# A change to a kernel

A Trainium2 kernel in raw Bass. Each change is traced through the code before it is run; then its result is given, and at the end why.

## The inputs

From the reference program:

~~~python
kernel_name = 'mk_decoder_postln_d1_seqx_r4_3c1b0a'
~~~

The reference program's inputs, by name, type and shape:

~~~text
x: float32 [16, 256, 256]
ctx_1024: float32 [16, 256, 256]
L0_attn_Wq: float32 [256, 256]
L0_attn_bq: float32 [256]
L0_attn_Wk: float32 [256, 256]
L0_attn_bk: float32 [256]
L0_attn_Wv: float32 [256, 256]
L0_attn_bv: float32 [256]
L0_attn_Wo: float32 [256, 256]
L0_attn_bo: float32 [256]
L0_xattn_in_proj_w: float32 [768, 256]
L0_xattn_in_proj_b: float32 [768]
L0_xattn_out_proj_w: float32 [256, 256]
L0_xattn_out_proj_b: float32 [256]
L0_ffn_router_weight: float32 [32, 256]
L0_ffn_router_bias: float32 [32]
L0_ffn_gate_w: float32 [32, 128, 256]
L0_ffn_up_w: float32 [32, 128, 256]
L0_ffn_down_w: float32 [32, 256, 128]
L0_ffn_shared_gate_w: float32 [256, 256]
L0_ffn_shared_up_w: float32 [256, 256]
L0_ffn_shared_down_w: float32 [256, 256]
~~~

## The kernel

This version passes the check below. Parts that the changes do not touch are left out, as marked.

~~~python
import numpy as np
import concourse.bass as bass
from concourse import mybir
from contextlib import ExitStack
P = 128
D = 256
DK = D // P
S = 256
T = S // P
H, HD = 16, 16
CH = 64
NP = H // 2
E, EI = 32, 128
GRP, GE = 4, E // 4
TOPK, TOPG = 4, 2
SH = 256
ROUTE_SCALE = 2.5
LN_EPS = 1e-5
BIG = 1e30
RW = D + 2
UNROLL = 8
ROWS = 16
YS = 4
FT = 2
STEPS = 12
VW = 2 * 2 * HD
SEMAPHORES = (
    "a_gb", "a_hg", "a_k", "a_norm", "a_num", "a_pTa", "a_pTb", "a_pr", "a_prT", "a_q", "a_sc", "a_sha", "a_shb",
    "a_tanh", "a_v", "a_vo", "a_x1", "a_x1T", "a_x2", "a_x2T", "a_xbT", "a_yb", "a_z", "g_frs", "g_iota", "g_pow1",
    "g_pow2", "g_row", "g_rs1", "g_rs2", "g_xc", "g_xc2", "ld_base", "ld_cT", "ld_const", "ld_qk", "ld_vo", "ld_w",
# ... lines 31 to 39 stand in the diff
    n = nseq * S
    blocks = (n * TOPK + E * (P - 1)) // P
    return n, P + n, blocks
def constants(nseq):
    n, region, blocks = shapes(nseq)
    p = np.arange(P)
    table = -(-blocks // UNROLL) * UNROLL
    parts = [
        np.eye(P),
        (p[:, None] < p[None, :]),
        np.ones((P, P)),
        (p[:, None] // HD % 2 == np.arange(2)[None]),
        np.concatenate([((np.arange(38)[None] - 6) % 8 // 2 == 0) & (p[:, None] // CH == (a + np.arange(38)[None]) % 2)
                        for a in range(2)], axis=1),
        np.concatenate([p[:, None] == 32 * q + np.arange(P)[None] // HD for q in range(4)], axis=1),
        np.tile(np.arange(E) * region + P + 1.0, (P, 1)),
        (p[:, None] <= np.arange(E)[None]),
        np.tile(np.arange(table), (P, 1)),
        p[:, None],
        n * TOPK + np.arange(blocks)[None, :] * P + p[:, None],
    ]
    at, out = 0, {}
    for name, a in zip(("ident", "before", "ones", "headmask", "denmask", "spread", "region", "upto", "blockno", "part", "nowhere"), parts):
        out[name] = (at, a.shape[1])
        at += a.shape[1]
    return out, np.concatenate([a.astype(np.float32) for a in parts], axis=1)
def build(nc, d, out):
    F32, I32 = mybir.dt.float32, mybir.dt.int32
    ALU, ACT, AX = mybir.AluOpType, mybir.ActivationFunctionType, mybir.AxisListType
    nseq = d["x"].shape[0]
    N, REGION, BLOCKS = shapes(nseq)
    CC, _ = constants(nseq)
    TABLE = CC["blockno"][1]
    TILES = N // P
    routed = nc.dram_tensor("routed", (E * REGION, RW), F32).ap()
    y = nc.dram_tensor("y", (TOPK * N + BLOCKS * P, D), F32).ap()
    base = nc.dram_tensor("base", (N, D), F32).ap()
    ctx = ExitStack()
    with ctx:
        def sb(name, shape, dt=F32):
            return ctx.enter_context(nc.sbuf_tensor(f"{name}_tile", shape, dt))
# ... lines 81 to 83 left out
        bank = [banks[:, b, :] for b in range(8)]
# ... lines 85 to 97 left out
        w_flat = w_expert[:, :, :].rearrange("p e n -> p (e n)")
        w_attn = w_flat[:, E * 3 * D - DK * 4 * D:].rearrange("p (k j n) -> p k j n", k=DK, j=4)
        bo_rows = w_flat[0:1, DK * 3 * P:DK * 3 * P + 2 * D].rearrange("p (j n) -> p j n", j=2)
        rep = w_flat[:, 0:DK * 3 * P].rearrange("p (k j n) -> p k j n", k=DK, j=3)
# ... lines 102 to 157 left out
        ve2 = [sa(f"ve2{u}", [P, T]) for u in range(2)]
        rs2 = sa("rs2", [P, T])
        x2 = [sa(f"x2{u}", [P, T, D]) for u in range(2)]
        x2T = sa("x2T", [P, DK, S])
        hs = sa("hs", [P, DK, S])
        acc_sb = sa("acc_sb", [P, T, D])
        row = sa("row", [P, TOPK, T, RW])
        sc = sa("sc", [P, T, E])
        sfc = sa("sfc", [P, T, E])
        g8 = sa("g8", [P, T, GRP, 8])
        gs = sa("gs", [P, T, GRP + 6])
        gm = sa("gm", [P, T, 8])
        gv = sa("gv", [P, T, 8])
        gr = sa("gr", [P, T, GRP + 6])
        gsel = sa("gsel", [P, T, GRP])
        tmp = sa("tmp", [P, T, E + 4])
        em = sa("em", [P, T, 8])
        ev = sa("ev", [P, T, 8])
        er = sa("er", [P, T, E + 4])
        msel = sa("msel", [P, T, E])
        wsum = sa("wsum", [P, T])
        wraw = sa("wraw", [P, T, E])
        mine = sa("mine", [P, T, TOPK, E])
        key = sa("key", [P, T, E])
        slot = sa("slot", [P, T, 8])
        idx = sa("idx", [P, T, TOPK], I32)
        ctx_a.close()
        past = sb("past", [E, TABLE])
        tab = sb("tab", [1, 4, TABLE])
        tab_i = sb("tab_i", [1, 2, TABLE], I32)
        onehot = sb("onehot", [E, TABLE])
        away = sb("away", [P, BLOCKS], I32)
# ... lines 190 to 198 stand in the diff
        base_sb = sb("base_sb", [P, TILES, D])
        f4 = [w_flat[:, u * TOPK * FT * D:(u + 1) * TOPK * FT * D].rearrange("p (k t d) -> p k t d", k=TOPK, t=FT)
              for u in range(STEPS)]
        fst = [sb(f"fst{u}", [P, FT, 6]) for u in range(STEPS)]
        fag = [sb(f"fag{u}", [P, FT, 2]) for u in range(STEPS)]
        fve = [sb(f"fve{u}", [P, FT]) for u in range(STEPS)]
        frs = [sb(f"frs{u}", [P, FT]) for u in range(STEPS)]
        fnmr = [sb(f"fnmr{u}", [P, FT]) for u in range(STEPS)]
        SEM = {name: sem(name) for name in SEMAPHORES}
        def after(e, semaphore, value):
            if value > 0:
                e.wait_ge(semaphore, value)
        class Own:
            def __init__(self, e, name):
                self.e, self.name, self.n = e, name, 0
            def __call__(self, ins):
                self.n += 1
                ins.then_inc(SEM[self.name], 1)
                self.e.wait_ge(SEM[self.name], self.n)
        def number(turn, u):
            return turn * UNROLL + u
        def values(engine, row, n):
            _, v = nc.values_load_multi_w_load_instructions(
                tab_i[0:1, row, n:n + UNROLL], engines=[engine], min_val=0, max_val=(E * REGION - P, (E - 1) * 3 * D)[row],
                skip_runtime_bounds_check_because="the table is clamped to the experts and their regions for any counts")
            return {n + u: v[u] for u in range(UNROLL)}
        blk = ctx.enter_context(nc.Block())
        def live(i):
            return 0 <= i < nseq
        def transpose(e, o, i):
            return e.transpose(o, i, ident)
        def pe_setup(e):
# ... lines 231 to 241 left out
            e.wait_ge(SEM["v_rep"], 1)
# ... lines 243 to 258 left out
        def pe_z(e, i):
            e.wait_ge(SEM["ld_xT"], 16 * (i + 1))
            after(e, SEM["a_pTb"], i - 1)
            after(e, SEM["v_key"], i - 3)
            after(e, SEM["v_mx"], i)
# ... lines 264 to 268 left out
        def pe_vo(e, i):
# ... lines 270 to 273 left out
            after(e, SEM["v_o"], i - 1)
# ... lines 275 to 295 left out
        def pe_av1(e, i):
            e.wait_ge(SEM["a_prT"], i + 1)
            e.wait_ge(SEM["a_vo"], i + 1)
            after(e, SEM["v_shb"], i)
# ... lines 300 to 304 left out
        def pe_x1T(e, i):
            e.wait_ge(SEM["a_x1"], i + 1)
            after(e, SEM["v_ve1"], min(i + 1, nseq))
# ... lines 308 to 311 left out
        def pe_k(e, i):
            e.wait_ge(SEM["ld_cT"], 16 * (i + 1))
            after(e, SEM["v_shb"], i)
# ... lines 315 to 339 left out
        def pe_scores2(e, i):
# ... lines 341 to 345 left out
            after(e, SEM["v_hs"], i - 2)
# ... lines 347 to 356 left out
        def pe_pTa(e, i):
            e.wait_ge(SEM["a_sha"], i + 1)
            after(e, SEM["v_shb"], min(i + 1, nseq))
# ... lines 360 to 364 left out
        def pe_pTb(e, i):
# ... lines 366 to 368 left out
            after(e, SEM["v_key"], i - 2)
            after(e, SEM["v_mx"], min(i + 2, nseq))
# ... lines 371 to 403 left out
        def pe_spread(e, i):
            e.wait_ge(SEM["v_rden"], i + 1)
            after(e, SEM["v_rden"], min(i + 1, nseq))
# ... lines 407 to 414 left out
        def pe_out2(e, i):
            e.wait_ge(SEM["v_o"], i + 1)
            after(e, SEM["v_h1"], i - 1)
            after(e, SEM["v_ve2"], i)
# ... lines 419 to 423 left out
        def pe_x2T(e, i):
            e.wait_ge(SEM["a_x2"], i + 1)
            after(e, SEM["a_sc"], i)
            after(e, SEM["v_o"], min(i + 2, nseq))
# ... lines 428 to 441 left out
        def pe_gate(e, i):
            e.wait_ge(SEM["a_x2T"], i + 1)
            e.wait_ge(SEM["ld_w"], 16 * 3)
            after(e, SEM["v_h1"], i)
            after(e, SEM["v_ve2"], min(i + 2, nseq))
# ... lines 447 to 451 left out
        def pe_up(e, i):
# ... lines 453 to 455 left out
            after(e, SEM["v_hs"], i)
# ... lines 457 to 461 left out
        def pe_shared_out(e, i):
            e.wait_ge(SEM["v_hs"], i + 1)
            after(e, SEM["a_num"], min(i + 3, nseq))
            after(e, SEM["a_q"], min(i + 4, nseq))
            after(e, SEM["a_vo"], min(i + 5, nseq))
            after(e, SEM["v_acc"], i)
            for t in range(T):
                for k in range(DK):
                    m = e.matmul(bank[0][:, t * D:(t + 1) * D], hs[:, k, t * P:(t + 1) * P], w_shared_out[:, k, :],
                                 start=k == 0, stop=k == DK - 1)
            m.then_inc(SEM["p_shout"], 1)
        def pe_rank(e, i):
            e.wait_ge(SEM["v_msel"], i + 1)
            after(e, SEM["a_pTb"], min(i + 3, nseq))
            after(e, SEM["v_key"], i)
            f = lambda a: a[:, :, :].rearrange("p t x -> p (t x)")
            e.matmul(bank[1][:, 0:T * E], c("before"), f(msel), start=True, stop=False)
            m = e.matmul(bank[1][:, 0:T * E], c("ones"), f(macc), start=False, stop=True)
            m.then_inc(SEM["p_rank"], 1)
        def pe_tables(e):
            e.wait_ge(SEM["v_key"], nseq)
            e.wait_ge(SEM["v_acc"], nseq)
            e.matmul(bank[7][0:E, 0:1], macc[:, 0, :], c("ones")[:, 0:1], start=True, stop=True)\
                .then_inc(SEM["p_tab"], 1)
            e.wait_ge(SEM["v_nblk"], 1)
            e.matmul(bank[7][0:E, 1:2], c("upto", E), nblk[:, :], start=True, stop=True).then_inc(SEM["p_tab"], 1)
            e.wait_ge(SEM["v_onehot"], 1)
            e.matmul(bank[5][0:1, 0:TABLE], counts[:, :], onehot[:, :], start=True, stop=True)
            e.matmul(bank[6][0:1, 0:TABLE], c("ones", E)[:, 0:1], past[:, :], start=True, stop=True)
            e.matmul(bank[6][0:1, TABLE:2 * TABLE], nblk[:, :], past[:, :], start=True, stop=True)\
                .then_inc(SEM["p_tab"], 1)
            e.wait_ge(SEM["v_adr"], 1)
            e.matmul(bank[5][:, 0:BLOCKS], c("ones", 1), tab[:, 3, 0:BLOCKS], start=True, stop=True)\
                .then_inc(SEM["p_tab"], 1)
# ... lines 496 to 510 stand in the diff
                                 xbT[u % 2][:, k * P:(k + 1) * P], start=k == 0, stop=k == DK - 1)
            m.then_inc(SEM["p_gu"], 1)
# ... lines 513 to 520 stand in the diff
            return a.rearrange("p t d -> p (t d)")
        def part(g, k):
            return flat(f4[g % STEPS][:, k, 0:OUTS[g][1], :])
        def base_rows(g):
            j, n = OUTS[g]
            return flat(base_sb[:, j:j + n, :])
        def sum_rows(g):
            return bank[g % 8][:, 0:OUTS[g][1] * D]
        def sync_out(e):
            for a in range(YS):
                e.wait_ge(SEM[f"st_y{a}"], 16 * ((BLOCKS - 1 - a) // YS + 1))
            for g, (j, n) in enumerate(OUTS):
                u = g % STEPS
                after(e, SEM[f"st_out{u}"], 16 * (g // STEPS))
                e.dma_start(f4[u][:, :, 0:n, :],
                            y[0:TOPK * N, :].rearrange("(k p j) d -> p k j d", k=TOPK, p=P)[:, :, j:j + n, :])\
                    .then_inc(SEM[f"ld_f{u}"], 16)
        def pe_out(e):
            def bases(g):
                e.matmul(sum_rows(g), ident, base_rows(g), start=True, stop=False)
            e.wait_ge(SEM["ld_base"], 16)
            e.wait_ge(SEM["a_xbT"], BLOCKS)
            bases(0)
            bases(1)
            e.wait_ge(SEM["v_hb"], BLOCKS)
            bases(2)
            bases(3)
            bases(4)
            bases(5)
            e.wait_ge(SEM["a_yb"], BLOCKS)
            bases(6)
            bases(7)
            for g in range(len(OUTS)):
                e.wait_ge(SEM[f"ld_f{g % STEPS}"], 16 * (g // STEPS + 1))
                after(e, SEM["v_sum"], g - 7)
# ... lines 556 to 558 left out
        def vec_out(e, ch):
            def sums(g):
# ... lines 561 to 565 left out
                e.tensor_tensor(part(g, 3), sum_rows(g), part(g, 3), ALU.add).then_inc(SEM["v_sum"], 1)
                e.wait_ge(SEM["v_sum"], g + 1)
# ... lines 568 to 573 left out
                e.tensor_scalar(fve[u][:, 0:n], fag[u][:, 0:n, 1], LN_EPS, None, ALU.add).then_inc(SEM["v_fve"], 1)
            def means(g):
                u, n = g % STEPS, OUTS[g][1]
                e.wait_ge(SEM["g_frs"], g + 1)
                e.scalar_tensor_tensor(fnmr[u][:, 0:n], fag[u][:, 0:n, 0], -1.0, frs[u][:, 0:n], ALU.mult, ALU.mult)\
                    .then_inc(SEM["v_nmr"], 1)
# ... lines 580 to 584 left out
        def pool_out(e):
            for g, (j, n) in enumerate(OUTS):
                u = g % STEPS
                e.wait_ge(SEM["v_fve"], g + 1)
                e.tensor_tensor(frs[u][:, 0:n], fve[u][:, 0:n], fhalf[:, 0:n], ALU.pow).then_inc(SEM["g_frs"], 1)
        def act_out(e):
            for g, (j, n) in enumerate(OUTS):
                u = g % STEPS
                e.wait_ge(SEM["v_nmr"], g + 1)
                for t in range(n):
                    m = e.activation(f4[u][:, 0, t, :], f4[u][:, 3, t, :], ACT.Identity, scale=frs[u][:, t:t + 1],
# ... lines 596 to 603 left out
        def _(e):
            pe_setup(e)
            e.wait_ge(SEM["v_setup"], 1)
            for t in range(nseq + 5):
# ... lines 608 to 613 left out
                if live(t):
                    if t == 0:
                        e.wait_ge(SEM["v_setup"], 2)
# ... lines 617 to 635 left out
                if live(t):
                    if t == 0:
                        e.wait_ge(SEM["v_setup"], 3)
# ... lines 639 to 659 left out
            e.wait_ge(SEM["v_tab"], 1)
# ... lines 661 to 666 left out
            for n in range(BLOCKS):
                b, u = n // UNROLL, n % UNROLL
                left = BLOCKS - n
                if n % UNROLL == UNROLL // 2 and left > UNROLL // 2:
                    w.update(values(mybir.EngineType.PE, 1, n + UNROLL // 2))
                if left > 3:
                    pe_xbT(e, b, u + 3)
                if left > 2:
                    pe_gu(e, b, u + 2)
                pe_down(e, b, u, w.pop(n))
# ... lines 677 to 685 left out
        def act_k(e, i):
            e.wait_ge(SEM["p_k"], i + 1)
            e.wait_ge(SEM["v_bk"], 1)
            after(e, SEM["p_s2"], i)
            for k in range(DK):
                for hh in range(2):
                    places = slice(0, 4, 3) if hh == 0 else slice(1, 3)
                    m = e.activation(
                        kM[:, k, :, :, :].rearrange("p (t a) h c -> p t (a h) c", a=2)[:, :, places, :],
                        bank[2][:, k * S:(k + 1) * S].rearrange("p (t a c) -> p t a c", a=2, c=CH),
                        ACT.Identity, scale=c("headmask")[:, hh:hh + 1], bias=bk_masked[:, k, hh:hh + 1])
# ... lines 697 to 709 left out
        def act_vo(e, i):
            e.wait_ge(SEM["p_vo"], i + 1)
            e.wait_ge(SEM["v_r"], i + 1)
# ... lines 713 to 716 left out
        def act_tanh(e, i):
            e.wait_ge(SEM["p_s1"], i + 1)
            e.wait_ge(SEM["v_r"], i + 1)
            after(e, SEM["a_pr"], i)
            after(e, SEM["v_mx"], i)
            for t in range(T):
                e.activation(t12[:, 0, t, :], bank[1][:, t * S:(t + 1) * S], ACT.Tanh, scale=0.5, bias=r_half[:, t:t + 1])
                m = e.activation(t12[:, 1, t, :], bank[1][:, t * S:(t + 1) * S], ACT.Tanh, bias=r_sb[:, t:t + 1])
            m.then_inc(SEM["a_tanh"], 1)
        def act_pr(e, i):
            e.wait_ge(SEM["v_mx"], i + 1)
            after(e, SEM["p_prT"], i)
            after(e, SEM["v_ve1"], i)
            for t in range(T):
                m = e.activation(pr[:, t, :], t12[:, 0, t, :], ACT.Exp, scale=0.1, bias=nmx[:, t:t + 1],
# ... lines 732 to 753 left out
        def act_sha(e, i):
            e.wait_ge(SEM["v_sha"], i + 1)
            f = sha[:, :, :].rearrange("p j x -> p (j x)")
            e.activation(f, f, ACT.Exp, scale=HD ** -0.5).then_inc(SEM["a_sha"], 1)
        def act_shb(e, i):
            e.wait_ge(SEM["v_shb"], i + 1)
            f = shb[:, :, :].rearrange("p j x -> p (j x)")
            e.activation(f, f, ACT.Exp, scale=HD ** -0.5).then_inc(SEM["a_shb"], 1)
# ... lines 762 to 769 left out
        def act_num(e, i):
            e.wait_ge(SEM["p_av2"], i + 1)
            after(e, SEM["p_out2"], i)
            after(e, SEM["v_o"], i)
            copy(e, num[:, :, :].rearrange("p a b -> p (a b)"), bank[0][:, :], "a_num")
        def act_norm1(e, i):
            e.wait_ge(SEM["g_rs1"], i + 1)
            after(e, SEM["g_xc2"], i)
            after(e, SEM["p_x1T"], i)
            for t in range(T):
                m = e.activation(x1[:, t, :], xc[:, t, :], ACT.Identity, scale=rs1[:, t:t + 1],
                                 bias=nmr1[:, t:t + 1])
            m.then_inc(SEM["a_x1"], 1)
        def act_norm2(e, i):
            e.wait_ge(SEM["g_rs2"], i + 1)
            after(e, SEM["g_row"], i - 1)
            after(e, SEM["p_x2T"], i - 1)
            after(e, SEM["v_acc"], i - 1)
            for t in range(T):
                m = e.activation(x2[i % 2][:, t, :], xc2[i % 2][:, t, :], ACT.Identity, scale=rs2[:, t:t + 1],
                                 bias=nmr2[:, t:t + 1])
            m.then_inc(SEM["a_x2"], 1)
        def act_sc(e, i):
            e.wait_ge(SEM["p_router"], i + 1)
            after(e, SEM["v_msel"], i)
            after(e, SEM["v_route"], i)
            e.activation(sc[:, :, :].rearrange("p a b -> p (a b)"), bank[7][:, 0:T * E], ACT.Tanh, scale=0.5)\
                .then_inc(SEM["a_sc"], 1)
        def act_gates(e, i):
            e.wait_ge(SEM["p_sg"], i + 1)
            after(e, SEM["p_shout"], i)
            after(e, SEM["v_h1"], i)
            after(e, SEM["v_hs"], i)
            e.activation(hs[:, :, :].rearrange("p a b -> p (a b)"), bank[6][:, :], ACT.Tanh, scale=0.5)\
                .then_inc(SEM["a_hg"], 1)
# ... lines 805 to 817 stand in the diff
            after(e, SEM[f"st_y{n % YS}"], 16 * (n // YS))
            e.activation(yb[n % YS][:, :], bank[6 + u % 2][:, 0:D], ACT.Copy, scale=rowsb[n % ROWS][:, D:D + 1])\
                .then_inc(SEM["a_yb"], 1)
        @blk.scalar
        def _(e):
            e.wait_ge(SEM["v_setup"], 1)
            for t in range(nseq + 5):
                if live(t - 3):
                    act_x2T(e, t - 3)
                if live(t):
                    act_z(e, t)
                if live(t):
                    act_vo(e, t)
                if live(t):
                    act_tanh(e, t)
                if live(t - 1):
                    act_sha(e, t - 1)
                if live(t - 3):
                    act_sc(e, t - 3)
                if live(t - 1):
                    act_shb(e, t - 1)
                if live(t):
                    act_pr(e, t)
                if live(t - 3):
                    act_gates(e, t - 3)
                if live(t):
                    act_prT(e, t)
                if live(t - 1):
                    act_pTa(e, t - 1)
                if live(t - 1):
                    act_pTb(e, t - 1)
                if live(t):
                    act_k(e, t)
# ... lines 851 to 862 left out
            e.wait_ge(SEM["v_tab"], 1)
# ... lines 864 to 868 left out
            for n in range(BLOCKS):
                b, u = n // UNROLL, n % UNROLL
                left = BLOCKS - n
                if left > 3:
                    act_xbT(e, b, u + 3)
                if left > 2:
# ... lines 875 to 877 left out
        def vec_r(e, i, ch):
# ... lines 879 to 881 left out
            after(e, SEM["v_mx"], i)
# ... lines 883 to 886 left out
            e.tensor_scalar(r_half[:, :], r_sb[:, :], 0.5, None, ALU.mult)
            e.tensor_scalar(r_neg[:, :], r_sb[:, :], -1.0, None, ALU.mult).then_inc(SEM["v_r"], 1)
        def vec_th(e, i, ch):
# ... lines 890 to 896 left out
            ch(e.scalar_tensor_tensor(f(t1), f(t2), 1.5, f(t1), ALU.mult, ALU.add))
            ch(e.tensor_reduce(mx[:, :], t1, AX.X, ALU.max))
            e.tensor_scalar(nmx[:, :], mx[:, :], -0.1, None, ALU.mult).then_inc(SEM["v_mx"], 1)
        def stats(e, ch, stats, aggr, neg, ve, told, src):
# ... lines 901 to 906 left out
            e.tensor_scalar(neg[:, :], aggr[:, :, 0], -1.0, None, ALU.mult)
            e.tensor_scalar(ve[:, :], aggr[:, :, 1], LN_EPS, None, ALU.add).then_inc(SEM[told], 1)
        def vec_x1(e, i, ch):
# ... lines 910 to 915 left out
            for t in range(T):
                m = e.scalar_tensor_tensor(xc[:, t, :], bank[5][:, t * D:(t + 1) * D], den[:, t:t + 1],
                                           xc[:, t, :], ALU.mult, ALU.add)
            ch(m)
            stats(e, ch, st1, ag1, neg1, ve1, "v_ve1", xc)
        def vec_mxa(e, i, ch):
            e.wait_ge(SEM["p_s2"], i + 1)
            m = e.tensor_reduce(mxa[:, :, :], banks[:, 2:6, 0:4 * CH].rearrange("p j (a b) -> p j a b", b=CH), AX.X, ALU.max)
            m.then_inc(SEM["v_mxa"], 1)
        def vec_sha(e, i, ch):
            e.wait_ge(SEM["v_mxa"], i + 1)
# ... lines 927 to 933 left out
            m.then_inc(SEM["v_sha"], 1)
        def vec_mxb(e, i, ch):
            e.wait_ge(SEM["p_s2"], i + 1)
            m = e.tensor_reduce(mxb[i % 2][:, :, :], banks[:, 2:6, 4 * CH:8 * CH].rearrange("p j (a b) -> p j a b", b=CH), AX.X, ALU.max)
            m.then_inc(SEM["v_mxb"], 1)
        def vec_shb(e, i, ch):
            e.wait_ge(SEM["v_mxb"], i + 1)
# ... lines 941 to 947 left out
            m.then_inc(SEM["v_shb"], 1)
        def vec_rden(e, i, ch):
            e.wait_ge(SEM["p_den"], i + 1)
            after(e, SEM["p_spread"], i - 1)
            e.reciprocal(rden[i % 2][:, :], bank[7][:, 0:P]).then_inc(SEM["v_rden"], 1)
        def vec_o(e, i, ch):
# ... lines 954 to 956 left out
            e.tensor_tensor(f, bank[7][:, :], f, ALU.mult).then_inc(SEM["v_o"], 1)
        def vec_x2(e, i, ch):
# ... lines 959 to 964 left out
            stats(e, ch, st2, ag2, neg2[i % 2], ve2[i % 2], "v_ve2", xc2[i % 2])
        def vec_route(e, i, ch):
            e.wait_ge(SEM["a_sc"], i + 1)
            after(e, SEM["v_msel"], i)
            ch(e.tensor_scalar(sc[:, :, :], sc[:, :, :], 0.5, 0.5, ALU.mult, ALU.add))
# ... lines 970 to 984 left out
            for t in range(T):
                m = e.tensor_tensor(tmp[:, t, 0:E].rearrange("p (a b) -> p a b", a=GRP),
                                    sfc[:, t, :].rearrange("p (a b) -> p a b", a=GRP),
                                    gsel[:, t, :].rearrange("p (a b) -> p a b", b=1).to_broadcast([P, GRP, GE]),
                                    ALU.mult)
# ... lines 990 to 997 left out
            m.then_inc(SEM["v_route"], 1)
        def vec_choice(e, i, ch):
            e.wait_ge(SEM["v_route"], i + 1)
            after(e, SEM["p_rank"], i)
            after(e, SEM["v_key"], i)
# ... lines 1003 to 1005 left out
            ch(e.tensor_tensor(wraw[:, :, :], sc[:, :, :], msel[:, :, :], ALU.mult))
# ... lines 1007 to 1009 left out
            for t in range(T):
                m = e.tensor_scalar(wraw[:, t, :], wraw[:, t, :], wsum[:, t:t + 1], 0.5 * ROUTE_SCALE,
                                    ALU.mult, ALU.mult)
            m.then_inc(SEM["v_msel"], 1)
        def vec_hs1(e, i, ch):
            e.wait_ge(SEM["a_hg"], i + 1)
            f = hs[:, :, :].rearrange("p a b -> p (a b)")
            e.scalar_tensor_tensor(f, f, 1.0, bank[6][:, :], ALU.add, ALU.mult).then_inc(SEM["v_h1"], 1)
        def vec_hs2(e, i, ch):
            e.wait_ge(SEM["p_su"], i + 1)
            e.wait_ge(SEM["v_h1"], i + 1)
            f = hs[:, :, :].rearrange("p a b -> p (a b)")
            e.tensor_tensor(f, f, bank[3][:, :], ALU.mult).then_inc(SEM["v_hs"], 1)
        def vec_key(e, i, ch):
# ... lines 1024 to 1028 left out
            ch(e.tensor_tensor(key[:, :, :], key[:, :, :], msel[:, :, :], ALU.mult))
# ... lines 1030 to 1036 left out
            ch(e.tensor_tensor(mine[:, :, :, :], mine[:, :, :, :],
                               wraw[:, :, :].rearrange("p t (k x) -> p t k x", k=1).to_broadcast([P, T, TOPK, E]),
                               ALU.mult))
# ... lines 1040 to 1042 left out
            e.tensor_scalar(idx[:, :, :], slot[:, :, 0:TOPK], -1.0, None, ALU.add).then_inc(SEM["v_idx1"], 1)
            e.tensor_scalar(row[:, :, :, D + 1].bitcast(I32), row[:, :, :, D + 1].bitcast(I32), float(T), None, ALU.add)
            e.tensor_reduce(row[:, :, :, D].rearrange("p k t -> p t k"), mine[:, :, :, :], AX.X, ALU.add)\
                .then_inc(SEM["v_key"], 1)
        def vec_acc(e, i, ch):
            e.wait_ge(SEM["p_shout"], i + 1)
            e.wait_ge(SEM["a_x2"], i + 1)
            after(e, SEM["st_base"], 16 * i)
            for t in range(T):
                m = e.scalar_tensor_tensor(acc_sb[:, t, :], bank[0][:, t * D:(t + 1) * D], 0.5, x2[i % 2][:, t, :],
                                           ALU.mult, ALU.add)
            m.then_inc(SEM["v_acc"], 1)
        def vec_tables(e, ch):
            e.wait_ge(SEM["p_tab"], 1)
            ch(e.tensor_copy(counts[:, :], bank[7][0:E, 0:1]))
            ch(e.tensor_scalar(cnt_i[:, :], counts[:, :], float(P - 1), None, ALU.add))
            ch(e.tensor_scalar(cnt_i[:, :], cnt_i[:, :], 7, None, ALU.logical_shift_right))
            e.tensor_copy(nblk[:, :], cnt_i[:, :]).then_inc(SEM["v_nblk"], 1)
            e.wait_ge(SEM["p_tab"], 2)
            ch(e.tensor_copy(upto[:, :], bank[7][0:E, 1:2]))
            e.tensor_tensor(start[:, :], upto[:, :], nblk[:, :], ALU.subtract)
            ch(e.tensor_scalar(past[:, :], c("blockno", E), upto[:, 0:1], None, ALU.is_ge))
            e.scalar_tensor_tensor(onehot[:, :], c("blockno", E), start[:, 0:1], past[:, :], ALU.is_ge, ALU.subtract)\
                .then_inc(SEM["v_onehot"], 1)
            e.wait_ge(SEM["p_tab"], 3)
            ch(e.tensor_tensor(tab[:, 0, :], c("blockno", 1), bank[6][0:1, TABLE:2 * TABLE], ALU.subtract))
            e.tensor_scalar(tab[:, 1, :], bank[6][0:1, 0:TABLE], float(E - 1), None, ALU.min)
            ch(e.tensor_scalar(tab[:, 2, :], bank[5][0:1, 0:TABLE], float(-P), None, ALU.add))
            e.scalar_tensor_tensor(tab[:, 3, :], tab[:, 0, :], float(P), tab[:, 2, :], ALU.mult, ALU.subtract)
            ch(e.scalar_tensor_tensor(tab[:, 0, :], tab[:, 0, :], float(P), tab[:, 2, :], ALU.mult, ALU.min))
            ch(e.scalar_tensor_tensor(tab[:, 0, :], tab[:, 1, :], float(REGION), tab[:, 0, :], ALU.mult, ALU.add))
            e.tensor_scalar(tab_i[:, 0, :], tab[:, 0, :], float(P), None, ALU.add).then_inc(SEM["v_adr"], 1)
            e.tensor_scalar(tab_i[:, 1, :], tab[:, 1, :], float(3 * D), None, ALU.mult).then_inc(SEM["v_tab"], 1)
            e.wait_ge(SEM["p_tab"], 4)
            ch(e.scalar_tensor_tensor(away[:, :], bank[5][:, 0:BLOCKS], c("part")[:, 0:1], c("nowhere"),
                                      ALU.is_gt, ALU.mult))
# ... lines 1079 to 1099 stand in the diff
            e.memset(half_neg[:, :], -0.5).then_inc(SEM["v_const"], 1)
            e.memset(zrow[:, :], 0.0).then_inc(SEM["v_zrow"], 1)
            e.wait_ge(SEM["v_zrow"], 1)
            e.wait_ge(SEM["ld_qk"], 16 * 2)
            for k in range(DK):
                for j, b in enumerate((b_attn[:, k, 0:1], b_attn[:, k, 2:3], b_attn[:, k, 3:4])):
                    m = e.tensor_scalar(rep[:, k, j, :], zrow[:, 0:P], b, None, ALU.add)
            m.then_inc(SEM["v_rep"], 1)
            e.wait_ge(SEM["p_setup"], 1)
            e.tensor_copy(g_qk[:, :, :].rearrange("p a b -> p (a b)"), bank[3][:, :])
            e.tensor_copy(g_vo[:, :, D], bank[4][:, DK:2 * DK])
            e.tensor_copy(g_bias[:, :, :], bank[4][:, 0:4].rearrange("p (j k) -> p k j", j=2)).then_inc(SEM["v_setup"], 1)
            e.wait_ge(SEM["p_setup"], 2)
            e.tensor_copy(g_vo[:, :, 0:D], bank[5][:, :].rearrange("p (a b) -> p a b", a=DK))
            e.tensor_copy(c_bqbk[:, :], bank[6][:, 0:1]).then_inc(SEM["v_setup"], 1)
            e.memset(fhalf[:, :], -0.5)
            e.memset(gs[:, :, :], -BIG)
            e.memset(gv[:, :, :], -BIG)
            e.memset(tmp[:, :, :], -BIG)
            e.memset(ev[:, :, :], -BIG)
            e.memset(vM[:, :, :, :], 0.0)
            ch(e.memset(macc[:, :, :], 0.0))
            e.wait_ge(SEM["g_iota"], 1)
            ch(e.tensor_copy(row[:, :, :, D + 1].bitcast(I32), dest_id[:, :, :]))
            e.wait_ge(SEM["ld_const"], 16 * 5)
            for k in range(DK):
                for hh in range(2):
                    m = e.tensor_scalar(bk_masked[:, k, hh:hh + 1], c("headmask")[:, hh:hh + 1], b_cross[:, k, 1:2], None,
                                        ALU.mult)
            m.then_inc(SEM["v_bk"], 1)
            for t in range(nseq + 5):
                if live(t - 1):
# ... lines 1132 to 1140 left out
                if live(t):
                    vec_th(e, t, ch)
                    if t == 0:
                        e.wait_ge(SEM["p_setup"], 3)
                        e.tensor_copy(c_out[:, :, :].rearrange("p a b -> p (a b)"), bank[6][:, :])\
                            .then_inc(SEM["v_setup"], 1)
                if live(t - 4):
                    vec_acc(e, t - 4, ch)
                if live(t - 3):
                    vec_route(e, t - 3, ch)
                if live(t):
                    vec_x1(e, t, ch)
                if live(t - 3):
                    vec_choice(e, t - 3, ch)
                if live(t - 1):
                    vec_rden(e, t - 1, ch)
                if live(t - 3):
                    vec_hs1(e, t - 3, ch)
                if live(t - 3):
                    vec_hs2(e, t - 3, ch)
                if live(t - 1):
                    vec_o(e, t - 1, ch)
                if live(t - 3):
                    vec_key(e, t - 3, ch)
                if live(t - 1):
                    vec_x2(e, t - 1, ch)
            vec_tables(e, ch)
            e.wait_ge(SEM["v_tab"], 1)
            e.wait_ge(SEM["ld_we"], 16 * nseq)
            w = values(mybir.EngineType.DVE, 1, 0)
            for n in range(WG):
                vec_wgu(e, 0, n, w.pop(n))
            for n in range(2):
                vec_idx(e, n)
            vec_hb(e, 0, 0)
            for n in range(BLOCKS):
                b, u = n // UNROLL, n % UNROLL
# ... lines 1178 to 1187 stand in the diff
        def pool_xc(e, i):
            e.wait_ge(SEM["ld_x"], 16 * (i + 1))
            after(e, SEM["a_x1"], i)
            after(e, SEM["g_rs1"], i)
            after(e, SEM["v_ve1"], i)
            for t in range(T):
                m = e.tensor_tensor(xc[:, t, :], x_sb[:, t, :], c_out[:, 0, :], ALU.add)
            m.then_inc(SEM["g_xc"], 1)
        def pool_rs1(e, i):
            e.wait_ge(SEM["v_ve1"], i + 1)
            after(e, SEM["a_x1"], i)
            e.tensor_tensor(rs1[:, :], ve1[:, :], half_neg[:, :], ALU.pow).then_inc(SEM["g_pow1"], 1)
            e.wait_ge(SEM["g_pow1"], i + 1)
            e.tensor_tensor(nmr1[:, :], neg1[:, :], rs1[:, :], ALU.mult).then_inc(SEM["g_rs1"], 1)
        def pool_rs2(e, i):
            e.wait_ge(SEM["v_ve2"], i + 1)
            after(e, SEM["a_x2"], i)
            e.tensor_tensor(rs2[:, :], ve2[i % 2][:, :], half_neg[:, :], ALU.pow).then_inc(SEM["g_pow2"], 1)
            e.wait_ge(SEM["g_pow2"], i + 1)
            e.tensor_tensor(nmr2[:, :], neg2[i % 2][:, :], rs2[:, :], ALU.mult).then_inc(SEM["g_rs2"], 1)
        def pool_row(e, i):
            e.wait_ge(SEM["a_x2"], i + 1)
            after(e, SEM["st_rowa"], 16 * TOPK * i)
            after(e, SEM["st_rowb"], 16 * TOPK * i)
            for k in range(TOPK):
                m = e.tensor_copy(row[:, k, :, 0:D], x2[i % 2][:, :, :])
            m.then_inc(SEM["g_row"], 1)
        def pool_xc2(e, i):
            e.wait_ge(SEM["a_x1"], i + 1)
            after(e, SEM["a_x2"], i - 1)
            after(e, SEM["g_rs2"], i - 1)
            after(e, SEM["v_ve2"], i - 1)
            for t in range(T):
                m = e.tensor_tensor(xc2[i % 2][:, t, :], x1[:, t, :], c_out[:, 1, :], ALU.add)
            m.then_inc(SEM["g_xc2"], 1)
        def pool_scattera(e, i):
            e.wait_ge(SEM["v_key"], i + 1)
            after(e, SEM["p_s2"], min(i + 4, nseq))
            for k in range(TOPK):
                e.indirect_dma_start(routed, bass.IndirectOffsetOnAxis(ap=idx[:, 0, k:k + 1], axis=0),
                                     row[:, k, 0, :], None).then_inc(SEM["st_rowa"], 16)
        def pool_scatterb(e, i):
            e.wait_ge(SEM["v_key"], i + 1)
            after(e, SEM["p_s2"], min(i + 4, nseq))
            for k in range(TOPK):
                e.indirect_dma_start(routed, bass.IndirectOffsetOnAxis(ap=idx[:, 1, k:k + 1], axis=0),
                                     row[:, k, 1, :], None).then_inc(SEM["st_rowb"], 16)
        @blk.gpsimd
        def _(e):
            e.iota(dest_id[:, :, :], [[N, TOPK], [1, T]], base=-T, channel_multiplier=TILES).then_inc(SEM["g_iota"], 1)
            e.wait_ge(SEM["v_setup"], 3)
            e.wait_ge(SEM["v_const"], 1)
            for t in range(nseq + 5):
                if live(t):
                    pool_xc(e, t)
                if live(t - 3):
                    pool_rs2(e, t - 3)
                if live(t - 4):
                    pool_scattera(e, t - 4)
                if live(t - 1):
                    pool_xc2(e, t - 1)
                if live(t - 4):
                    pool_scatterb(e, t - 4)
                if live(t):
                    pool_rs1(e, t)
                if live(t - 3):
# ... lines 1254 to 1260 stand in the diff
        @blk.sync
        def _(e):
            def load_xT(e, i):
                after(e, SEM["p_s1"], i)
                after(e, SEM["p_vo"], i)
                after(e, SEM["p_z"], i)
                e.dma_start(xT[:, :, :], d["xT"][bass.ds(i, 1), :, :].rearrange("a p (k s) -> p (a k) s", k=DK))\
                    .then_inc(SEM["ld_xT"], 16)
            def load_x(e, i):
                after(e, SEM["g_xc"], i)
                e.dma_start(x_sb[:, :, :], d["x"][bass.ds(i, 1), :, :].rearrange("a (t p) d -> p (a t) d", p=P))\
                    .then_inc(SEM["ld_x"], 16)
            def load_c(e, i):
                after(e, SEM["p_k"], i)
                after(e, SEM["p_v"], i)
                e.dma_start(cT[:, :, :, :, :].rearrange("p k t a s -> p (k t a s)"),
                            d["ctxT"][bass.ds(i, 1), :, :].rearrange("a p s -> p (a s)"))\
                    .then_inc(SEM["ld_cT"], 16)
            def store_acc(e, i):
                e.wait_ge(SEM["v_acc"], i + 1)
                e.dma_start(base.rearrange("(p j) d -> p j d", p=P)[:, i * T:(i + 1) * T, :], acc_sb[:, :, :])\
                    .then_inc(SEM["st_base"], 16)
            def load_rest(e, i):
                if i == 0:
                    e.wait_ge(SEM["v_setup"], 3)
                    e.wait_ge(SEM["v_zrow"], 1)
                    e.dma_start(routed.rearrange("(e r) w -> r e w", e=E)[0:P, :, :],
                                zrow[:, :].rearrange("p (e w) -> p e w", e=1).to_broadcast([P, E, RW]))\
                        .then_inc(SEM["st_zrow"], 16)
                share = E // nseq * 3 * D
                e.dma_start(w_flat[:, bass.ds(i * share, share)],
                            d["w_expert"].rearrange("p e n -> p (e n)")[:, bass.ds(i * share, share)])\
                    .then_inc(SEM["ld_we"], 16)
            e.dma_start(w_attn[:, :, 0:2, :], d["w_attn"][:, :, 0:2, :]).then_inc(SEM["ld_qk"], 16)
            e.dma_start(b_attn[:, :, :], d["b_attn"]).then_inc(SEM["ld_qk"], 16)
            load_xT(e, 0)
            e.dma_start(w_attn[:, :, 2:4, :], d["w_attn"][:, :, 2:4, :]).then_inc(SEM["ld_vo"], 16)
            e.dma_start(const[:, :], d["const"]).then_inc(SEM["ld_const"], 16)
            e.dma_start(b_cross[:, :, :], d["b_cross"]).then_inc(SEM["ld_const"], 16)
            e.dma_start(bo_rows[:, :, :], d["bo_rows"]).then_inc(SEM["ld_const"], 16)
            e.dma_start(w_cross[:, :, :, :], d["w_cross"]).then_inc(SEM["ld_const"], 16)
            e.dma_start(bias_router[:, :], d["bias_router"]).then_inc(SEM["ld_const"], 16)
            load_c(e, 0)
            load_x(e, 0)
            e.dma_start(w_router[:, :, :], d["w_router"]).then_inc(SEM["ld_w"], 16)
            e.dma_start(w_shared_in[:, :, :], d["w_shared_in"]).then_inc(SEM["ld_w"], 16)
            e.dma_start(w_shared_out[:, :, :], d["w_shared_out"]).then_inc(SEM["ld_w"], 16)
            for t in range(nseq + 5):
                if live(t) and t > 0:
                    load_xT(e, t)
                if live(t) and t > 0:
                    load_x(e, t)
                if live(t) and t > 0:
                    load_c(e, t)
                if live(t - 5):
                    store_acc(e, t - 5)
                if live(t - 1):
                    load_rest(e, t - 1)
            e.wait_ge(SEM["v_adr"], 1)
            e.wait_ge(SEM["st_zrow"], 16)
            e.wait_ge(SEM["st_rowa"], 16 * TOPK * nseq)
            e.wait_ge(SEM["st_rowb"], 16 * TOPK * nseq)
            for n in range(BLOCKS):
# ... lines 1324 to 1330 stand in the diff
                    e.wait_ge(SEM["st_base"], 16 * nseq)
                    e.dma_start(base_sb[:, :, :], base.rearrange("(p j) d -> p j d", p=P)).then_inc(SEM["ld_base"], 16)
            sync_out(e)
_SHARED = ("w_attn", "b_attn", "b_cross", "bo_rows", "w_cross", "bias_router", "w_router", "w_shared_in",
           "w_shared_out", "w_expert")
def layouts(i):
    f = lambda n: np.asarray(i[n])
    rows = lambda w: w.reshape(DK, P, *w.shape[1:]).swapaxes(0, 1)
    x, ctx = f("x"), f("ctx_1024")
    cols = lambda a: a.transpose(0, 2, 1).reshape(-1, DK, P, S).transpose(0, 2, 1, 3).reshape(-1, P, DK * S)
    ip, ib = f("L0_xattn_in_proj_w"), f("L0_xattn_in_proj_b")
    gu = np.concatenate([f("L0_ffn_gate_w"), f("L0_ffn_up_w")], axis=1)
    gu = gu.transpose(2, 0, 1).reshape(DK, P, E, 2 * EI).transpose(1, 2, 0, 3).reshape(P, E, 2 * D)
    return {
        "x": x,
        "xT": cols(x),
        "ctxT": cols(ctx).reshape(-1, P, DK * T, 2, CH)[:, :, :, [0, 1, 0], :].reshape(-1, P, 3 * DK * T * CH),
        "w_attn": np.stack([rows(f("L0_attn_Wq")), rows(f("L0_attn_Wk")), rows(f("L0_attn_Wv")),
                            rows(f("L0_attn_Wo").T)], axis=2),
        "b_attn": np.stack([rows(f("L0_attn_bq")), rows(f("L0_attn_bk")), rows(f("L0_attn_bv")),
                            rows(ib[2 * D:])], axis=2),
        "b_cross": np.stack([rows(ib[:D]), rows(ib[D:2 * D])], axis=2),
        "bo_rows": np.stack([f("L0_attn_bo"), f("L0_xattn_out_proj_b")])[None],
        "w_cross": np.stack([rows(ip[:D].T), rows(ip[D:2 * D].T), rows(ip[2 * D:].T),
                             rows(f("L0_xattn_out_proj_w").T)], axis=2),
        "bias_router": np.tile(f("L0_ffn_router_bias"), (P, 1)),
        "w_router": rows(f("L0_ffn_router_weight").T),
        "w_shared_in": rows(np.concatenate([f("L0_ffn_shared_gate_w"), f("L0_ffn_shared_up_w")], axis=0).T),
        "w_shared_out": rows(f("L0_ffn_shared_down_w").T),
        "w_expert": np.concatenate([gu, f("L0_ffn_down_w").transpose(2, 0, 1)], axis=2),
        "const": constants(x.shape[0])[1],
    }
# ... lines 1363 to 1374 left out
~~~

## The check

Each version is built for the chip and then run in the instruction-level simulator with its race detector on. The run must end, and the outputs must be finite and agree with the reference within bounds. A version can fail by a data race, a semaphore race, a deadlock, NaN or inf, wrong values, a read of memory that it has not written, or a refusal by the build. The simulator fills memory that was never written with NaN and refuses most reads of bytes that still belong to an earlier tile.

## Change 1, to the kernel above

~~~diff
--- before.py
+++ after.py
@@ -31,9 +31,9 @@
     "ld_we", "ld_x", "ld_xT", "p_av1", "p_av2", "p_den", "p_down", "p_gu", "p_k", "p_out2", "p_pTa", "p_pTb",
     "p_prT", "p_q", "p_rank", "p_router", "p_s1", "p_s2", "p_setup", "p_sg", "p_shout", "p_spread", "p_su", "p_sum",
     "p_tab", "p_v", "p_vo", "p_x1T", "p_x2T", "p_xbT", "p_z", "st_base", "st_rowa", "st_rowb", "st_zrow", "v_acc",
-    "v_adr", "v_bk", "v_const", "v_fve", "v_h1", "v_hb", "v_hb1", "v_hs", "v_idx", "v_idx1", "v_key", "v_msel",
-    "v_mx", "v_mxa", "v_mxb", "v_nblk", "v_nmr", "v_o", "v_onehot", "v_own", "v_r", "v_rden", "v_rep", "v_route",
-    "v_setup", "v_sha", "v_shb", "v_sum", "v_tab", "v_ve1", "v_ve2", "v_wgu", "v_zrow",
+    "v_adr", "v_bk", "v_const", "v_fve", "v_h1", "v_hb", "v_hb1", "v_hs", "v_idx1", "v_key", "v_msel", "v_mx",
+    "v_mxa", "v_mxb", "v_nblk", "v_nmr", "v_o", "v_onehot", "v_own", "v_r", "v_rden", "v_rep", "v_route", "v_setup",
+    "v_sha", "v_shb", "v_sum", "v_tab", "v_ve1", "v_ve2", "v_zrow",
     *(f"{n}{u}" for n in ("ld_f", "st_out") for u in range(STEPS)),
     *(f"ld_row{u}" for u in range(ROWS)), *(f"st_y{u}" for u in range(YS)))
 def shapes(nseq):
@@ -190,9 +190,9 @@
         rowsb = [sb(f"rowsb{u}", [P, RW]) for u in range(ROWS)]
         idcol = [sb(f"idcol{u}", [P, 1], I32) for u in range(ROWS)]
         xbT = [sb(f"xbT{u}", [P, D]) for u in range(2)]
-        gb = [sb(f"gb{u}", [P, EI]) for u in range(2)]
+        gb = [sb(f"gb{u}", [P, EI]) for u in range(4)]
         hb1 = [sb(f"hb1_{u}", [P, EI]) for u in range(2)]
-        hb = [sb(f"hb{u}", [P, EI]) for u in range(2)]
+        hb = [sb(f"hb{u}", [P, EI]) for u in range(4)]
         WG = 4
         wgu = [sb(f"wgu{u}", [P, DK * D]) for u in range(WG)]
         yb = [sb(f"yb{u}", [P, D]) for u in range(YS)]
@@ -496,15 +496,12 @@
         def pe_xbT(e, b, u):
             n = number(b, u)
             e.wait_ge(SEM[f"ld_row{n % ROWS}"], 16 * (n // ROWS + 1))
-            after(e, SEM["a_xbT"], n - 1)
             for k in range(DK):
                 m = transpose(e, bank[u % 2][:, k * P:(k + 1) * P], rowsb[n % ROWS][:, k * P:(k + 1) * P])
             m.then_inc(SEM["p_xbT"], 1)
         def pe_gu(e, b, u):
             n = number(b, u)
             e.wait_ge(SEM["a_xbT"], n + 1)
-            e.wait_ge(SEM["v_wgu"], n + 1)
-            after(e, SEM["v_hb"], n - 3)
             for h in range(2):
                 for k in range(DK):
                     m = e.matmul(bank[2 + u % 4][:, h * P:(h + 1) * P], wgu[u % WG][:, k * D + h * EI:k * D + (h + 1) * EI],
@@ -513,8 +510,7 @@
         def pe_down(e, b, u, w):
             n = number(b, u)
             e.wait_ge(SEM["v_hb"], n + 1)
-            after(e, SEM["a_yb"], n - 1)
-            e.matmul(bank[6 + u % 2][:, 0:D], hb[u % 2][:, :], w_flat[:, bass.ds(w + 2 * D, D)],
+            e.matmul(bank[6 + u % 2][:, 0:D], hb[u % 4][:, :], w_flat[:, bass.ds(w + 2 * D, D)],
                      start=True, stop=True).then_inc(SEM["p_down"], 1)
         OUTS = [(j, min(FT, TILES - 1 - j)) for j in range(0, TILES - 1, FT)] + [(TILES - 1, 1)]
         def flat(a):
@@ -805,13 +801,11 @@
         def act_xbT(e, b, u):
             n = number(b, u)
             e.wait_ge(SEM["p_xbT"], n + 1)
-            after(e, SEM["p_gu"], n - 1)
             copy(e, xbT[u % 2][:, :], bank[u % 2][:, 0:D], "a_xbT")
         def act_gb(e, b, u):
             n = number(b, u)
             e.wait_ge(SEM["p_gu"], n + 1)
-            after(e, SEM["v_hb"], n - 1)
-            e.activation(gb[u % 2][:, :], bank[2 + u % 4][:, 0:EI], ACT.Tanh, scale=0.5).then_inc(SEM["a_gb"], 1)
+            e.activation(gb[u % 4][:, :], bank[2 + u % 4][:, 0:EI], ACT.Tanh, scale=0.5).then_inc(SEM["a_gb"], 1)
         def act_yb(e, b, u):
             n = number(b, u)
             e.wait_ge(SEM["p_down"], n + 1)
@@ -1079,21 +1073,18 @@
         def vec_hb(e, b, u):
             n = number(b, u)
             e.wait_ge(SEM["a_gb"], n + 1)
-            e.scalar_tensor_tensor(hb1[u % 2][:, :], gb[u % 2][:, :], 1.0, bank[2 + u % 4][:, 0:EI],
+            e.scalar_tensor_tensor(hb1[u % 2][:, :], gb[u % 4][:, :], 1.0, bank[2 + u % 4][:, 0:EI],
                                    ALU.add, ALU.mult).then_inc(SEM["v_hb1"], 1)
             e.wait_ge(SEM["v_hb1"], n + 1)
-            after(e, SEM["p_down"], n - 1)
-            e.tensor_tensor(hb[u % 2][:, :], hb1[u % 2][:, :], bank[2 + u % 4][:, EI:2 * EI], ALU.mult)\
+            e.tensor_tensor(hb[u % 4][:, :], hb1[u % 2][:, :], bank[2 + u % 4][:, EI:2 * EI], ALU.mult)\
                 .then_inc(SEM["v_hb"], 1)
         def vec_idx(e, n):
             e.wait_ge(SEM[f"ld_row{n % ROWS}"], 16 * (n // ROWS + 1))
-            after(e, SEM[f"st_y{n % YS}"], 16 * ((n - ROWS) // YS + 1))
             e.tensor_tensor(idcol[n % ROWS][:, :], rowsb[n % ROWS][:, D + 1:RW].bitcast(I32), away[:, n:n + 1],
-                            ALU.max).then_inc(SEM["v_idx"], 1)
+                            ALU.max)
         def vec_wgu(e, b, u, w):
             n = number(b, u)
-            after(e, SEM["p_gu"], n - WG + 1)
-            e.tensor_copy(wgu[u % WG][:, :], w_flat[:, bass.ds(w, DK * D)]).then_inc(SEM["v_wgu"], 1)
+            e.tensor_copy(wgu[u % WG][:, :], w_flat[:, bass.ds(w, DK * D)])
         @blk.vector
         def _(e):
             ch = Own(e, "v_own")
@@ -1178,10 +1169,10 @@
                 left = BLOCKS - n
                 if n % UNROLL == 2 and left > 6:
                     w.update(values(mybir.EngineType.DVE, 1, n + 6))
+                if left > WG:
+                    vec_wgu(e, b, u + WG, w.pop(n + WG))
                 if left > 1:
                     vec_hb(e, b, u + 1)
-                if left > WG:
-                    vec_wgu(e, b, u + WG, w.pop(n + WG))
                 if left > 2:
                     vec_idx(e, n + 2)
             vec_out(e, ch)
@@ -1254,7 +1245,6 @@
                     pool_row(e, t - 3)
             for n in range(BLOCKS):
                 e.wait_ge(SEM["a_yb"], n + 1)
-                e.wait_ge(SEM["v_idx"], n + 1)
                 e.indirect_dma_start(y, bass.IndirectOffsetOnAxis(ap=idcol[n % ROWS][:, :], axis=0), yb[n % YS][:, :],
                                      None).then_inc(SEM[f"st_y{n % YS}"], 16)
             pool_out(e)
@@ -1324,7 +1314,6 @@
                 if n % UNROLL == 0:
                     at = values(mybir.EngineType.SP, 0, n)
                 if n >= ROWS:
-                    e.wait_ge(SEM["p_xbT"], n - ROWS + 1)
                     e.wait_ge(SEM[f"st_y{n % YS}"], 16 * ((n - ROWS) // YS + 1))
                 e.dma_start(rowsb[n % ROWS][:, :], routed[bass.ds(at[n], P), :]).then_inc(SEM[f"ld_row{n % ROWS}"], 16)
                 if n == ROWS:
~~~

### Trace

1. Hunks in order.
   - `SEMAPHORES` loses `v_idx` and `v_wgu`.
   - `gb` and `hb` grow from 2 to 4 buffers of [128, 128] fp32.
   - `pe_xbT` loses its wait on `a_xbT` (banks 0/1).
   - `pe_gu` loses its waits on `v_wgu` and `v_hb` (`wgu`, banks 2 to 5).
   - `pe_down` loses its wait on `a_yb` (banks 6/7) and reads `hb[u % 4]`.
   - `act_xbT` loses its wait on `p_gu` (`xbT`). `act_gb` loses `v_hb` and writes `gb[u % 4]`.
   - `vec_hb` loses `p_down` and uses the four slots.
   - `vec_idx` loses its wait on `st_y` and its increment. `vec_wgu` loses its wait on `p_gu` and its increment.
   - The vector loop now places `vec_wgu(n+4)` ahead of `vec_hb(n+1)`.
   - The Pool loop loses its wait on `v_idx`, and the sync loop its wait on `p_xbT`.

2. Space and leftovers. Four more tiles of 512 bytes add 2 KiB per partition. The total cannot be formed from the printed lines. No printed line names `v_idx` or `v_wgu` any longer.

3. Loop orders, with B = `BLOCKS`. PE in trip n runs xbT(n+3), gu(n+2), down(n). Vector runs wgu(n+4), hb(n+1), idx(n+2). Scalar runs xbT(n+3) and then lines 875-877 under and after `if left > 2:`. These are not printed in full. The Trainium skill's TensorE page says matmuls start and complete in program order, and it calls the ACT and DVE queues strict FIFO.

4. `gb` reuse: can act_gb(m) overwrite `gb[m % 4]` before vec_hb(m-4) has read it? It waits `p_gu` >= m+1. gu(m) stands in PE trip m-2, after down(m-3), which waited `v_hb` >= m-2. For m = 10, `v_hb` >= 8 covers hb(7), hence hb(6). The same chain frees bank 2 + m%4 for gu(m).

5. `hb` reuse: vec_hb(m) writes the slot that down(m-4) read. It waits `a_gb` >= m+1, which follows gu(m), which PE issued behind down(m-3). Matmuls complete in order, so down(m-4) has finished. `hb1` has two slots, both written and read on Vector, and `v_hb1` still stands between each write and its read.

6. `wgu` overwrite: vec_wgu(n+4) reuses slot n%4, last read by gu(n). In Vector trip n it follows vec_hb(n), which waited `a_gb` >= n+1, hence `p_gu` >= n+1. For n = 0, hb(0) ran in the prologue. This direction is ordered.

7. `wgu` read in steady state: does gu(m) see the copy for m? vec_wgu(m) runs in Vector trip m-4 ahead of hb(m-3). gu(m) follows down(m-3), which waits `v_hb` >= m-2. For m = 10, down(7) needs hb(7), issued in trip 6 right after wgu(10). For m = 3, down(0) waits for hb(0), which follows copies 0 to 3. This explains the swapped Vector lines.

8. `wgu` read for m = 0, 1, 2: no down(m-3) exists. gu(2) stands in PE trip 0 before down(0), while gu(0) and gu(1) come before the loop, since the loop starts at u+2. The printed wait in gu(0) is only `e.wait_ge(SEM["a_xbT"], n + 1)`. That comes from act_xbT(0), which waits `p_xbT` >= 1, which waits `ld_row0` >= 16, which sync issues after `v_adr`, `st_zrow`, `st_rowa` and `st_rowb`. PE and Scalar also wait `v_tab` >= 1.

9. Where is vec_wgu(0) against those? Vector increments `v_adr` and `v_tab` inside `vec_tables`, then waits `p_tab` >= 4, computes `away`, waits `ld_we`, loads registers and only then copies `wgu[0]` to `wgu[3]`. All of this lies after the last Vector increment that PE's chain includes. The first Vector increment after the copies is `v_hb1` in hb(0), which itself waits `a_gb` >= 1, hence gu(0). So no semaphore after the copy can reach gu(0). gu(2) has the wait `a_xbT` >= 3 and no Vector increment in its printed chain either. Lines 661-666 and 864-868 are left out, but no increment on Vector's queue lies between the copies and hb(0), because `vec_wgu` and `vec_idx` now signal nothing. An unseen wait in PE's prologue therefore could not order gu(0) behind the copy of `wgu[0]`. This is a write on Vector and a read on PE that nothing orders.

10. Banks 6/7: down(m) overwrites what act_yb(m-2) reads. In mid-loop, gu(m+2) precedes down(m) and waits `a_xbT` >= m+3. act_xbT(m+2) stands in Scalar trip m-1, behind act_yb(m-2), so this closes. At the tail, down(B-2) has no gu(B). Its chain is hb(B-2), then gb(B-2). If gb(B-2) sits before yb(B-4) in Scalar trip B-4, as the `if left > 2:` header suggests, yb(B-4) is not covered. The same holds for down(B-1) against yb(B-3). That would be a second conflict, in PSUM, but its deciding order is in lines left out.

11. `xbT` and banks 0/1: act_xbT(m) waits for xbT(m), which PE issues after gu(m-2). pe_xbT(m) follows gu(m-2), which waited `a_xbT` >= m-1. Both close for m >= 3. For m = 2 the order of the PE prologue decides, and that is not printed.

12. `idcol`: idx(m) runs before hb(m) on Vector, and the scatter of m waits `a_yb` >= m+1, which follows down(m) and hb(m). Row reload n waits for `st_y` of n-16, which implies xbT, idx and yb of n-16 are done. `ld_row` then covers the removed wait in `vec_idx`. Both are sound.

13. Weighing. In time the copies to `wgu` probably land before gu(0), since gu(0) needs a row DMA, transposes and a Scalar copy first, so finite and even right values are likely. The race detector, however, looks for an ordering, and the first three `wgu` slots have none. That is met before the possible tail conflict on banks 6/7. The forecast is a data race on `wgu[0]` between `vec_wgu` and `pe_gu`.

Verdict before the run: it fails with a data race (chance of passing: 5 in 100).

### Result

The version failed with a data race.

~~~text
RaceCondition: Single-core race (core 0)
READ(wgu0_tile) without proper synchronization with prior op WRITE(wgu0_tile) which is DVE instruction #1292, but this READ is only synchronized with DVE instructions through #1290.
Prior Instruction I-12222 : DVE TensorCopy out=[dt.float32@wgu0_tile_set:[[512, 128], [1, 512]]] in=[dt.float32@w_expert_tile_set:R[DVE_tmp_12225][[24576, 128], [1, 512]]] 
[cut]
~~~

## Trying a fix

Step 9 found it: the WRITE of wgu0_tile, DVE #1292, is `vec_wgu(0)`; the READ is `pe_gu(0)`, ordered only through #1290. The first three reads need `v_wgu` back. Step 10's likely second gap, at the last two `pe_down` calls, needs `a_yb`.

~~~diff
--- before.py
+++ after.py
@@ -34,5 +34,5 @@
     "v_adr", "v_bk", "v_const", "v_fve", "v_h1", "v_hb", "v_hb1", "v_hs", "v_idx1", "v_key", "v_msel", "v_mx",
     "v_mxa", "v_mxb", "v_nblk", "v_nmr", "v_o", "v_onehot", "v_own", "v_r", "v_rden", "v_rep", "v_route", "v_setup",
-    "v_sha", "v_shb", "v_sum", "v_tab", "v_ve1", "v_ve2", "v_zrow",
+    "v_sha", "v_shb", "v_sum", "v_tab", "v_ve1", "v_ve2", "v_wgu", "v_zrow",
     *(f"{n}{u}" for n in ("ld_f", "st_out") for u in range(STEPS)),
     *(f"ld_row{u}" for u in range(ROWS)), *(f"st_y{u}" for u in range(YS)))
@@ -503,4 +503,6 @@
             n = number(b, u)
             e.wait_ge(SEM["a_xbT"], n + 1)
+            if n < WG - 1:
+                e.wait_ge(SEM["v_wgu"], n + 1)
             for h in range(2):
                 for k in range(DK):
@@ -511,4 +513,6 @@
             n = number(b, u)
             e.wait_ge(SEM["v_hb"], n + 1)
+            if n >= BLOCKS - 2:
+                after(e, SEM["a_yb"], n - 1)
             e.matmul(bank[6 + u % 2][:, 0:D], hb[u % 4][:, :], w_flat[:, bass.ds(w + 2 * D, D)],
                      start=True, stop=True).then_inc(SEM["p_down"], 1)
@@ -1085,5 +1089,5 @@
         def vec_wgu(e, b, u, w):
             n = number(b, u)
-            e.tensor_copy(wgu[u % WG][:, :], w_flat[:, bass.ds(w, DK * D)])
+            e.tensor_copy(wgu[u % WG][:, :], w_flat[:, bass.ds(w, DK * D)]).then_inc(SEM["v_wgu"], 1)
         @blk.vector
         def _(e):
~~~

Blocks 0 to 2 now wait for their own copies; from block 3 on, the `v_hb` wait in `pe_down(n - 3)` covers them. Later `v_wgu` increments follow the counted ones on Vector. The tail waits name `act_yb(n - 2)`, whose matmul PE has already issued, so no cycle arises. The space total is unchanged, with one more semaphore. The left-out PE and Scalar prologues could still hide a conflict at block 2 on bank 0 or `xbT`. Chance of passing: 84 in 100.

The patched version passed the check.

The pass confirms that the `wgu` conflict is gone; the patched version was not run on a chip. The patch cures the fault and gives up the removal of `v_wgu` only for blocks 0 to 2, though every copy increments it. The `a_yb` wait for the last two blocks guesses at Scalar's left-out loop lines: no run tested it alone, so its need is not proven. The pass shows no conflict at block 2.

## Why change 1 failed

The Trainium skill's architecture page gives the deciding rule: engines meet only through semaphores, and unsynchronised access to the same memory is a real hazard. Before the change, `e.wait_ge(SEM["v_wgu"], n + 1)` protected these reads in every block. A chip is exposed too. Whether the matmul would ever overtake the copy there is not run.

The trace in hindsight. The forecast was right. Step 9 decided it, with PE's chain from step 8 and the later blocks closed by step 7. Steps 8 and 9 touch left-out prologue lines, but step 9 shows that Vector signals nothing between its copies and `hb(0)`, so no unseen wait could order `gu(0)`. For blocks 1 and 2 the printed lines show no order, but the left-out PE lines could hold a wait, and the message names only `wgu0_tile`. Step 10's mid-loop and tail order and step 11's case of block 2 rested on left-out lines. The failing run stopped at `wgu0_tile`, so the tail conflict was never shown; the patched version orders the tail, which leaves step 10's doubt unproven. It adds no wait for step 11's case, and it passed.

To carry over. When a cross-engine wait is dropped because a later stage's wait implies it, check the first blocks, for which that later stage has not yet run, and the last ones, where the implying instruction no longer exists.
